# A change to a kernel

A Trainium2 kernel in raw Bass. Each change is traced through the code before it is run; then its result is given, and at the end why.

## The inputs

From the reference program:

~~~python
kernel_name = 'mk_dlrm_tower_d1_rec_r8_8f63c8'
~~~

The reference program's inputs, by name, type and shape:

~~~text
r_dense_features: float32 [2048, 128]
ids: int32 [2048, 26]
tbl_0: float32 [1250, 128]
tbl_1: float32 [1000, 128]
tbl_2: float32 [1250, 128]
tbl_3: float32 [12500, 128]
tbl_4: float32 [1250, 128]
tbl_5: float32 [1000, 128]
tbl_6: float32 [125000, 128]
tbl_7: float32 [1000, 128]
tbl_8: float32 [1250, 128]
tbl_9: float32 [1000, 128]
tbl_10: float32 [12500, 128]
tbl_11: float32 [1250, 128]
tbl_12: float32 [1250, 128]
tbl_13: float32 [1250, 128]
tbl_14: float32 [1250, 128]
tbl_15: float32 [1250, 128]
tbl_16: float32 [1250, 128]
tbl_17: float32 [1000, 128]
tbl_18: float32 [1250, 128]
tbl_19: float32 [1250, 128]
tbl_20: float32 [1000, 128]
tbl_21: float32 [1250, 128]
tbl_22: float32 [1000, 128]
tbl_23: float32 [12500, 128]
tbl_24: float32 [1000, 128]
tbl_25: float32 [1000, 128]
W_top1: float32 [607, 512]
b_top1: float32 [512]
W_top2: float32 [512, 256]
b_top2: float32 [256]
W_top3: float32 [256, 1]
~~~

## The kernel

This version passes the check below.

~~~python
from contextlib import ExitStack
import numpy as np
import concourse.bass as bass
from concourse import mybir
F32, F32R, I32 = mybir.dt.float32, mybir.dt.float32r, mybir.dt.int32
ALU = mybir.AluOpType
RELU = mybir.ActivationFunctionType.Relu
P = 128
BATCH, D, FEATURES = 2048, 128, 26
TILES = BATCH // P
PER_BLOCK = 4
BLOCKS = TILES // PER_BLOCK
LAST = BLOCKS - 1
COLS = PER_BLOCK * P
PER_HALF = 2
HALF_COLS = PER_HALF * P
VECTORS = FEATURES + 1
REACH = (VECTORS - 1) // 2
PAIRS = VECTORS * REACH
H1, H2 = 512, 256
LAYER1, LAYER2 = H1 // P, H2 // P
LOOKED_UP = {0: 1250, 1: 1000, 5: 1000, 7: 1000, 9: 1000, 17: 1000, 20: 1000, 22: 1000, 24: 1000, 25: 1000}
LOOK_FEATURES = list(LOOKED_UP)
ROW_FEATURES = [f for f in range(FEATURES) if f not in LOOKED_UP]
N_ROW, N_LOOK = len(ROW_FEATURES), len(LOOK_FEATURES)
LOOKS = BLOCKS * N_LOOK
SLOT_VECTORS = [0] + [f + 1 for f in ROW_FEATURES] + [f + 1 for f in LOOK_FEATURES]
LOOK_SLOT = 1 + N_ROW
ROWS_K = 125
ROWS_SPRAY = ROWS_K - ROWS_K % 16
CHUNKS = [LOOKED_UP[f] // ROWS_K for f in LOOK_FEATURES]
TABLE_PLACES = 4
HOT_PLACES = 20
ID_PLACES = 3
LOOK_PLACES = 15
SPLIT_AHEAD = 2
HIGH, LOW = range(2)
IN_GROUP = 4
N_GROUPS = N_ROW // IN_GROUP
IN_QUAD = 4
QUADS = P // IN_QUAD
SPAN = P // IN_QUAD
PER_BANK = 16
FILLS = QUADS // PER_BANK
WRAPPED = VECTORS + REACH
F_PER_K = P // REACH
K_PAIRS = F_PER_K * REACH
K_TILES = 1 + PAIRS // K_PAIRS
PAIR_SLICES = K_TILES - 1
STORES = 2
PAIR_LOADS = PAIR_SLICES * IN_QUAD
WEIGHT_LOADS = 7
SHORT_BANKS, LOOK_BANKS, OUT_BANKS = N_GROUPS, 2, 2
UNITS = [(m, 0, COLS) for m in range(LAST)] + [(LAST, 0, HALF_COLS), (LAST, HALF_COLS, HALF_COLS + P),
                                               (LAST, HALF_COLS + P, COLS)]
STORED = [(t, PER_HALF) for t in range(0, TILES - PER_HALF, PER_HALF)] + [(TILES - 2, 1), (TILES - 1, 1)]
OUTS = LAYER1 + LAYER2 + 1
FIRST, SECOND, THIRD = range(LAYER1), range(LAYER1, LAYER1 + LAYER2), LAYER1 + LAYER2
HALVES_AFTER = [6, 5, 5, 4]
FIRST_MOVES = [(0, 8), (8, N_LOOK)]
LOOKS_BEFORE_TURN = 4
def halves(s):
    c = CHUNKS[s % N_LOOK]
    return [range(c // 2), range(c // 2, c)]
def chunks_before(s):
    return s // N_LOOK * sum(CHUNKS) + sum(CHUNKS[:s % N_LOOK])
HALF_ENDS = [chunks_before(s) + part[-1] + 1 for s in range(LOOKS) for part in halves(s)]
def look_steps(half):
    s, h = divmod(half, 2)
    part = list(halves(s)[h])
    return [("look", s, part[:2]), ("look", s, part[2:])]
def out_steps(v):
    return ([("product", v, i, k) for i in FIRST for k in range(K_TILES)]
            + [("product", v, i, k) for i in SECOND for k in range(LAYER1)] + [("third", v)])
def matmuls(step):
    return 2 * len(step[2]) if step[0] == "look" else 2
def merge(looks, outs, spread):
    at = [(spread * (i + 0.5) / len(looks), 0, i) for i in range(len(looks))]
    at += [((i + 0.5) / len(outs), 1, i) for i in range(len(outs))]
    return [(looks, outs)[which][i] for _, which, i in sorted(at)]
def work_after(t):
    m, u = divmod(t, PER_BLOCK)
    if m == LAST:
        half = out_steps(LAST)
        return [out_steps(LAST - 1)[:12], out_steps(LAST - 1)[12:-1], half[:6],
                half[6:] + out_steps(LAST + 1) + out_steps(LAST + 2)][u]
    first = (m + 1) * 2 * N_LOOK + sum(HALVES_AFTER[:u])
    looks = [step for half in range(first, first + HALVES_AFTER[u]) for step in look_steps(half)]
    outs = out_steps(m - 1)[6 * u:6 * u + 6] if m > 0 else []
    return merge(looks, outs, 0.8 if u == PER_BLOCK - 1 else 1.0)
def steps_after(t):
    ahead = [("turn", t + 1, g) for g in range(N_GROUPS) if t + 1 < TILES]
    m, u = divmod(t, PER_BLOCK)
    if m > 1 and u == 0:
        ahead = out_steps(m - 2)[-1:] + ahead
    if t == TILES - 2:
        ahead = ahead + out_steps(LAST - 1)[-1:]
    return ahead + work_after(t)
STEPS = [steps_after(t) for t in range(TILES)]
START = [step for half in range(2 * N_LOOK) for step in look_steps(half)]
START[4 * LOOKS_BEFORE_TURN:4 * LOOKS_BEFORE_TURN] = [("turn", 0, g) for g in range(N_GROUPS)]
def done_in(steps):
    ends = []
    for step in steps:
        if step[0] == "turn":
            ends.append(step)
        elif step[0] == "look" and step[2][-1] == CHUNKS[step[1] % N_LOOK] - 1:
            ends.append(("look", step[1]))
        elif step[0] == "third":
            ends.append(("out", step[1], THIRD))
        elif step[0] == "product" and step[3] == (K_TILES if step[2] in FIRST else LAYER1) - 1:
            ends.append(("out", step[1], step[2]))
    return ends
ENDS = [done_in(steps) for steps in STEPS]
def looks_in(t):
    return [end[1] for end in ENDS[t] if end[0] == "look"]
def moves_by(t):
    return sum(len(move_parts(tile)) for tile in range(t + 1))
def move_parts(t):
    m, u = divmod(t, PER_BLOCK)
    wrap = -m * N_LOOK % LOOK_PLACES
    parts = FIRST_MOVES if u == 0 else [(0, N_LOOK)]
    cut = []
    for a, b in parts:
        cut += [(a, wrap), (wrap, b)] if a < wrap < b else [(a, b)]
    return cut
def out_number(v, i):
    return v * OUTS + i
def part_of(t):
    h = next(h for h, (first, tiles) in enumerate(STORED) if first <= t < first + tiles)
    return h, t - STORED[h][0]
def unit_parts(v):
    return [h for h, (first, _) in enumerate(STORED) if unit_of(first)[0] == v]
def unit_of(t):
    m, u = divmod(t, PER_BLOCK)
    v = next(v for v, (of, a, b) in enumerate(UNITS) if of == m and a <= u * P < b)
    return v, u - UNITS[v][1] // P
def unit_tiles(v):
    return (UNITS[v][2] - UNITS[v][1]) // P
def pair_rows():
    at = {}
    for a in range(VECTORS):
        for b in range(a + 1, VECTORS):
            at[a, b] = D + len(at)
    rows = []
    for f in range(VECTORS):
        for k in range(1, REACH + 1):
            pair = SLOT_VECTORS[f], SLOT_VECTORS[(f + k) % VECTORS]
            rows.append(at[min(pair), max(pair)])
    return rows
def build(nc, dense, ids, ids_by_feature, tables, W1, b1, W2, b2, W3, y):
    with ExitStack() as ctx:
        def sb(name, shape, dt=F32):
            return ctx.enter_context(nc.sbuf_tensor(name, shape, dt))
        def sem(name):
            return ctx.enter_context(nc.semaphore(name))
        def bank(name):
            return ctx.enter_context(nc.psum_tensor(name, [P, 512], F32))
        all_ids = sb("all_ids", [P, TILES, N_ROW], I32)
        spread_ids = sb("spread_ids", [P, ID_PLACES, COLS], I32)
        rows = sb("rows", [P, 2, N_ROW, D])
        whole_table, low_table, high_table = [], [], []
        for i in range(TABLE_PLACES):
            shape = [P, max(CHUNKS[s % N_LOOK] for s in range(i, LOOKS, TABLE_PLACES)), D]
            with nc.sbuf_tensor(f"whole_table{i}", shape, F32) as whole:
                pass
            whole_table.append(whole)
            low_table.append(sb(f"low_table{i}", shape, F32R))
            high_table.append(sb(f"high_table{i}", shape, F32R))
        table_parts = [high_table, low_table]
        one_hot = sb("one_hot", [P, HOT_PLACES, COLS], F32R)
        chunk_row = {c: sb(f"chunk_row{c}", [P, c]) for c in sorted(set(CHUNKS))}
        identity = sb("identity", [P, P])
        looked_up = sb("looked_up", [P, LOOK_PLACES, COLS])
        all_combined = sb("all_combined", [P, P * VECTORS + SPAN - VECTORS])
        combined = all_combined[:, 0:P * VECTORS].rearrange("d (p v) -> d p v", v=VECTORS)
        all_dots = sb("all_dots", [P, 2, VECTORS * PER_HALF * QUADS])
        dense_cols = sb("dense_cols", [P, 2, COLS])
        pairs = sb("pairs", [P, PAIR_SLICES, COLS])
        with nc.sbuf_tensor("w1_again", [P, H1], F32) as w1_again:
            pass
        hidden1 = sb("hidden1", [P, LAYER1, COLS])
        hidden2 = sb("hidden2", [P, LAYER2, PER_BLOCK, P])
        w1 = sb("w1", [P, K_TILES, H1])
        w2 = sb("w2", [P, LAYER1, H2])
        w3 = sb("w3", [P, LAYER2])
        bias1 = sb("bias1", [P, LAYER1])
        bias2 = sb("bias2", [P, LAYER2])
        y_sb = sb("y_sb", [P, TILES])
        block_scratch = [nc.dram_tensor(f"block_scratch{i}", (P, WRAPPED, PER_HALF * QUADS), F32).ap() for i in range(2)]
        last_scratch = [nc.dram_tensor(f"last_scratch{i}", (P, WRAPPED, STORED[2 * LAST + i][1] * QUADS), F32).ap()
                        for i in range(len(STORED) - 2 * LAST)]
        short_bank = [bank(f"short_bank{i}") for i in range(SHORT_BANKS)]
        look_bank = [bank(f"look_bank{i}") for i in range(LOOK_BANKS)]
        out_bank = [bank(f"out_bank{i}") for i in range(OUT_BANKS)]
        ids_loaded = sem("ids_loaded")
        spread_loaded = [sem(f"spread_loaded{i}") for i in range(ID_PLACES)]
        table_loaded = [sem(f"table_loaded{i}") for i in range(TABLE_PLACES)]
        table_high = sem("table_high")
        table_split = sem("table_split")
        weights_loaded = sem("weights_loaded")
        weights_folded = sem("weights_folded")
        identity_cleared = sem("identity_cleared")
        constants_ready = sem("constants_ready")
        gathered = [[sem(f"gathered{i}_{g}") for g in range(N_GROUPS)] for i in range(2)]
        dense_loaded = [sem(f"dense_loaded{i}") for i in range(2)]
        one_hot_ready = sem("one_hot_ready")
        half_done = sem("half_done")
        look_copied = sem("look_copied")
        look_moved = sem("look_moved")
        turned_done = sem("turned_done")
        even_copied = sem("even_copied")
        odd_copied = sem("odd_copied")
        dense_copied = sem("dense_copied")
        dots_done = sem("dots_done")
        dots_copied = sem("dots_copied")
        out_done = sem("out_done")
        out_copied = sem("out_copied")
        late_copied = sem("late_copied")
        scratch_stored = [sem(f"scratch_stored{i}") for i in range(5)]
        pairs_loaded = [sem(f"pairs_loaded{i}") for i in range(4)]
        y_stored = sem("y_stored")
        block = ctx.enter_context(nc.Block())
        ids_by_tile = ids.rearrange("(p t) f -> p t f", t=TILES)
        def fill_bank(b):
            return short_bank[N_GROUPS - FILLS + b]
        def group_views(t, g):
            slot = 1 + g * IN_GROUP
            return (combined[:, :, slot:slot + IN_GROUP],
                    short_bank[g][:].rearrange("d (s p) -> d p s", s=IN_GROUP))
        def landed(t, g):
            return gathered[t % 2][g], (t // 2 + 1) * 16 * IN_GROUP
        def part_stored(h):
            if h < 2 * LAST:
                return scratch_stored[h % 2], STORES * 16 * (h // 2 + 1)
            return scratch_stored[2 + h - 2 * LAST], STORES * 16
        def loaded(v):
            return pairs_loaded[max(0, v - LAST + 1)], PAIR_LOADS * len(unit_parts(v)) * 16 * (v + 1 if v < LAST else 1)
        def copied(n):
            return (out_copied, n + 1) if n < LAST * OUTS else (late_copied, n + 1 - LAST * OUTS)
        def dots_of(h):
            first, tiles = STORED[h]
            at = first % PER_HALF * VECTORS * QUADS
            return all_dots[:, first // PER_HALF % 2, at:at + VECTORS * tiles * QUADS].rearrange(
                "p (c q) -> p c q", c=VECTORS)
        def scratch_of(h):
            return block_scratch[h % 2] if h < 2 * LAST else last_scratch[h - 2 * LAST]
        def store_dots(h):
            to, of = scratch_of(h), dots_of(h)
            return [(to[:, 1:VECTORS, :], of[:, 1:VECTORS, :]), (to[:, VECTORS:WRAPPED, :], of[:, 0:REACH, :])]
        def load_pairs(v, h, k, j):
            first, tiles = STORED[h]
            u = first - UNITS[v][0] * PER_BLOCK - UNITS[v][1] // P
            to = pairs[0:K_PAIRS, k, UNITS[v][1]:UNITS[v][2]].rearrange("p (j q) -> p j q", j=IN_QUAD)
            step = WRAPPED + 1
            at = step * F_PER_K * k + 1
            of = scratch_of(h)[j * SPAN:(j + 1) * SPAN].rearrange("f g q -> (f g) q")[at:at + step * F_PER_K]
            of = of.rearrange("(f k) q -> f k q", k=step)[:, 0:REACH]
            return to[:, j, u * QUADS:(u + tiles) * QUADS], of
        def bias_and_place(v, i):
            m, a, b = UNITS[v]
            of = out_bank[out_number(v, i) % OUT_BANKS]
            if i in FIRST:
                return bias1[:, i:i + 1], hidden1[:, i, a:b], of[:, 0:b - a]
            o = i - LAYER1
            return (bias2[:, o:o + 1],
                    hidden2[:, o, a // P:b // P, :].rearrange("h u (i j) -> h j u i", j=IN_QUAD),
                    of[:, 0:b - a].rearrange("h (j u i) -> h j u i", j=IN_QUAD, u=unit_tiles(v)))
        def result_and_place(v):
            m, a, b = UNITS[v]
            return (y_sb[:, m * PER_BLOCK + a // P:m * PER_BLOCK + b // P],
                    out_bank[out_number(v, THIRD) % OUT_BANKS][:, a // P:b // P])
        @block.sync
        def _(sp):
            def load_dense(m):
                if m > 1:
                    sp.wait_ge(out_done, out_number(m - 2, LAYER1))
                    sp.wait_ge(dense_copied, (m - 1) * PER_BLOCK)
                sp.dma_start(dense_cols[:, m % 2, :], dense[:, m * COLS:(m + 1) * COLS]).then_inc(dense_loaded[m % 2], 16)
            def load_ids(s):
                m, n = divmod(s, N_LOOK)
                i = s % ID_PLACES
                sp.dma_start(spread_ids[:, i, :], ids_by_feature[m:m + 1, n, :].to_broadcast([P, COLS])).then_inc(
                    spread_loaded[i], 16)
            def load_table(s):
                n, i = s % N_LOOK, s % TABLE_PLACES
                t = tables[LOOK_FEATURES[n]].rearrange("(p c) d -> p c d", c=CHUNKS[n])
                for a, b in ((0, ROWS_SPRAY), (ROWS_SPRAY, ROWS_K)):
                    sp.dma_start(whole_table[i][a:b, 0:CHUNKS[n], :], t[a:b]).then_inc(table_loaded[i], 16)
            def load_ahead(s):
                if s + ID_PLACES < LOOKS:
                    sp.wait_ge(one_hot_ready, 2 * (s + 1))
                    load_ids(s + ID_PLACES)
                if s + TABLE_PLACES < LOOKS:
                    sp.wait_ge(half_done, 2 * (s + 1))
                    load_table(s + TABLE_PLACES)
            def load_weights():
                sp.dma_start(w1[:, 0, :], W1[0:D, :]).then_inc(weights_loaded, 16)
                sp.dma_start(w1_again[:], W1[D + PAIRS:D + PAIRS + D, :]).then_inc(weights_loaded, 16)
                sp.dma_start(w1[0:K_PAIRS, 1:K_TILES, :],
                             W1[D:D + PAIRS, :].rearrange("(k p) n -> p k n", p=K_PAIRS)).then_inc(weights_loaded, 16)
                sp.dma_start(w2[:], W2.rearrange("(k p) n -> p k n", p=P)).then_inc(weights_loaded, 16)
                with nc.allow_non_contiguous_dma(reason="a few hundred words of biases, once"):
                    sp.dma_start(w3[:], W3.rearrange("(k p) o -> p (k o)", p=P)).then_inc(weights_loaded, 16)
                    sp.dma_start(bias1[:], b1.rearrange("(k p) -> p k", p=P)).then_inc(weights_loaded, 16)
                    sp.dma_start(bias2[:], b2.rearrange("(k p) -> p k", p=P)).then_inc(weights_loaded, 16)
            def store_part(h, stores):
                sp.wait_ge(dots_copied, sum(STORED[h]) * FILLS)
                if h > 1 and h % 2 == 0 and h < 2 * LAST:
                    sp.wait_ge(*loaded(h // 2 - 1))
                for to, of in store_dots(h)[0:stores]:
                    sp.dma_start(to, of).then_inc(part_stored(h)[0], 16)
            def load_part(h, samples):
                v = unit_of(STORED[h][0])[0]
                sp.wait_ge(*part_stored(h))
                if v > 0:
                    sp.wait_ge(out_done, out_number(UNITS[v][0] - 1, LAYER1))
                for j in samples:
                    for k in range(PAIR_SLICES):
                        to, of = load_pairs(v, h, k, j)
                        sp.dma_start(to, of).then_inc(loaded(v)[0], 16)
            sp.dma_start(all_ids[:], ids_by_tile).then_inc(ids_loaded, 16)
            for s in range(ID_PLACES):
                load_ids(s)
                load_table(s)
            for s in range(ID_PLACES, TABLE_PLACES):
                load_table(s)
            load_dense(0)
            load_dense(1)
            for s in range(N_LOOK):
                load_ahead(s)
            load_weights()
            for t in range(TILES):
                m, u = divmod(t, PER_BLOCK)
                looks = looks_in(t)
                last = t == TILES - 1
                ends = [h for h, part in enumerate(STORED) if t + 1 == sum(part)]
                for h in ends:
                    if h % 2 == 1 and h < 2 * LAST:
                        load_part(h - 1, range(IN_QUAD))
                    store_part(h, 1 if last else STORES)
                for s in looks[:1]:
                    load_ahead(s)
                for h in ends:
                    if h % 2 == 1 or h >= 2 * LAST:
                        load_part(h, range(IN_QUAD // 2) if last else range(IN_QUAD))
                for s in looks[1:]:
                    load_ahead(s)
                if u == PER_BLOCK - 2 and m > 0 and m + 1 < BLOCKS:
                    load_dense(m + 1)
            sp.wait_ge(*copied(LAST * OUTS - 1))
            sp.wait_ge(*copied(len(UNITS) * OUTS - 1))
            sp.dma_start(y.rearrange("(p t) o -> p (t o)", t=TILES), y_sb[:]).then_inc(y_stored, 16)
            sp.wait_ge(y_stored, 16)
        @block.gpsimd
        def _(pool):
            def gather(t):
                for slot in range(N_ROW):
                    nc.gpsimd.indirect_dma_start(
                        rows[:, t % 2, slot, :], None, tables[ROW_FEATURES[slot]][:, :],
                        bass.IndirectOffsetOnAxis(ap=all_ids[:, t, slot:slot + 1], axis=0)).then_inc(
                            gathered[t % 2][slot // IN_GROUP], 16)
            nc.gpsimd.memset(identity[:], 0.0).then_inc(identity_cleared, 1)
            nc.gpsimd.memset(all_combined[:, P * VECTORS:], 0.0).then_inc(constants_ready, 1)
            for c in chunk_row:
                nc.gpsimd.iota(chunk_row[c][:], pattern=[[1, c]], base=0, channel_multiplier=c,
                               allow_small_or_imprecise_dtypes=True).then_inc(constants_ready, 1)
            pool.wait_ge(identity_cleared, 1)
            nc.gpsimd.affine_select(out=identity[:], in_=identity[:], compare_op=ALU.not_equal, fill=1.0, base=0,
                                    pattern=[[-1, P]], channel_multiplier=1).then_inc(constants_ready, 1)
            pool.wait_ge(ids_loaded, 16)
            gather(0)
            gather(1)
            for t in range(TILES - 2):
                pool.wait_ge(turned_done, (t + 1) * N_GROUPS)
                gather(t + 2)
        @block.tensor
        def _(pe):
            def look_up(s, chunks):
                c_all = CHUNKS[s % N_LOOK]
                if chunks[0] == 0:
                    if s >= LOOK_BANKS:
                        pe.wait_ge(look_copied, s - LOOK_BANKS + 1)
                    pe.wait_ge(table_split, s + 1)
                h = int(chunks[0] >= c_all // 2)
                pe.wait_ge(one_hot_ready, 2 * s + h + 1)
                for c in chunks:
                    for part in (HIGH, LOW):
                        last = nc.tensor.matmul(look_bank[s % LOOK_BANKS][:], table_parts[part][s % TABLE_PLACES][0:ROWS_K, c, :],
                                                one_hot[0:ROWS_K, (chunks_before(s) + c) % HOT_PLACES, :],
                                                start=(c == 0 and part == HIGH), stop=(c == c_all - 1 and part == LOW))
                if chunks[-1] in (c_all // 2 - 1, c_all - 1):
                    last.then_inc(half_done, 1)
            def out_use(v, i):
                return out_bank[out_number(v, i) % OUT_BANKS]
            def wait_for_bank(v, i):
                if out_number(v, i) >= OUT_BANKS:
                    pe.wait_ge(*copied(out_number(v, i) - OUT_BANKS))
            def product(v, i, k):
                m, a, b = UNITS[v]
                if k == 0:
                    wait_for_bank(v, i)
                if i in FIRST:
                    if i == 0 and k == 0:
                        pe.wait_ge(weights_folded, 1)
                        pe.wait_ge(dense_loaded[m % 2], (m // 2 + 1) * 16)
                    if i == 0 and k == 1:
                        pe.wait_ge(*loaded(v))
                    rows_k, last_k = (P if k == 0 else K_PAIRS), K_TILES - 1
                    weight = w1[0:rows_k, k, i * P:(i + 1) * P]
                    of = dense_cols[:, m % 2, a:b] if k == 0 else pairs[0:K_PAIRS, k - 1, a:b]
                else:
                    o, last_k = i - LAYER1, LAYER1 - 1
                    pe.wait_ge(*copied(out_number(v, k)))
                    weight, of = w2[:, k, o * P:(o + 1) * P], hidden1[:, k, a:b]
                last = nc.tensor.matmul(out_use(v, i)[:, 0:b - a], weight, of, start=(k == 0), stop=(k == last_k))
                if k == last_k:
                    last.then_inc(out_done, 1)
            def third(v):
                m, a, b = UNITS[v]
                wait_for_bank(v, THIRD)
                pe.wait_ge(*copied(out_number(v, THIRD) - 1))
                for u in range(a // P, b // P):
                    for k in range(LAYER2):
                        last = nc.tensor.matmul(out_use(v, THIRD)[:, u:u + 1], hidden2[:, k, u, :], w3[:, k:k + 1],
                                                start=(k == 0), stop=(k == LAYER2 - 1))
                last.then_inc(out_done, 1)
            def turn_group(t, g):
                if t > 0 and g >= N_GROUPS - FILLS:
                    pe.wait_ge(dots_copied, t * FILLS - N_GROUPS + g + 1)
                if t == 0 and g == 0:
                    pe.wait_ge(constants_ready, 2 + len(chunk_row))
                pe.wait_ge(*landed(t, g))
                for q in range(IN_GROUP):
                    last = nc.tensor.transpose(short_bank[g][:, q * P:(q + 1) * P], rows[:, t % 2, g * IN_GROUP + q, :],
                                               identity[:])
                last.then_inc(turned_done, 1)
            def dot_tile(t):
                pe.wait_ge(even_copied, (t + 1) * N_GROUPS // 2)
                pe.wait_ge(odd_copied, (t + 1) * N_GROUPS // 2)
                pe.wait_ge(dense_copied, t + 1)
                pe.wait_ge(look_moved, moves_by(t))
                for b in range(FILLS):
                    for q in range(PER_BANK):
                        for j in range(IN_QUAD):
                            at = ((b * PER_BANK + q) * IN_QUAD + j) * VECTORS
                            last = nc.tensor.matmul(fill_bank(b)[j * SPAN:(j + 1) * SPAN, q * VECTORS:(q + 1) * VECTORS],
                                                    all_combined[:, at:at + SPAN], all_combined[:, at:at + VECTORS],
                                                    start=True, stop=True)
                    last.then_inc(dots_done, 1)
            def work(steps):
                for kind, *of in steps:
                    if kind == "look":
                        look_up(*of)
                    elif kind == "product":
                        product(*of)
                    elif kind == "third":
                        third(*of)
                    else:
                        turn_group(*of)
            work(START)
            for t in range(TILES):
                dot_tile(t)
                work(STEPS[t])
        @block.scalar
        def _(act):
            def high_part(s):
                if s >= LOOKS:
                    return
                i, c = s % TABLE_PLACES, CHUNKS[s % N_LOOK]
                if s >= TABLE_PLACES:
                    act.wait_ge(half_done, 2 * (s - TABLE_PLACES + 1))
                act.wait_ge(table_loaded[i], (s // TABLE_PLACES + 1) * 32)
                nc.scalar.copy(high_table[i][0:ROWS_K, 0:c, :], whole_table[i][0:ROWS_K, 0:c, :]).then_inc(table_high, 1)
            def copy_look(s):
                if s >= LOOK_PLACES:
                    act.wait_ge(look_moved, moves_by((s - LOOK_PLACES) // N_LOOK * PER_BLOCK + PER_BLOCK - 1))
                act.wait_ge(half_done, 2 * (s + 1))
                nc.scalar.copy(looked_up[:, s % LOOK_PLACES, :], look_bank[s % LOOK_BANKS][:]).then_inc(look_copied, 1)
            def wait_for_tile(t):
                if t > 0:
                    act.wait_ge(dots_done, t * FILLS)
            def move_looks(t, of_part):
                m, u = divmod(t, PER_BLOCK)
                for a, b in move_parts(t):
                    if u == 0 and not of_part[0] <= a < of_part[1]:
                        continue
                    s = m * N_LOOK + a
                    act.wait_ge(look_copied, m * N_LOOK + b)
                    wait_for_tile(t)
                    place = s % LOOK_PLACES
                    nc.scalar.copy(combined[:, :, LOOK_SLOT + a:LOOK_SLOT + b],
                                   looked_up[:, place:place + b - a, u * P:(u + 1) * P].rearrange("d n p -> d p n")).then_inc(
                                       look_moved, 1)
            def copy_dense(t):
                m, u = divmod(t, PER_BLOCK)
                v, place = unit_of(t)
                _, a, b = UNITS[v]
                act.wait_ge(dense_loaded[m % 2], (m // 2 + 1) * 16)
                wait_for_tile(t)
                nc.scalar.copy(
                    combined[:, :, 0].rearrange("d (i j) -> d j i", j=IN_QUAD),
                    dense_cols[:, m % 2, a:b].rearrange("d (j u i) -> d u j i", j=IN_QUAD, u=unit_tiles(v))[:, place]).then_inc(
                        dense_copied, 1)
            def copy_group(t, g):
                act.wait_ge(turned_done, t * N_GROUPS + g + 1)
                wait_for_tile(t)
                to, of = group_views(t, g)
                nc.scalar.copy(to, of).then_inc(odd_copied, 1)
            def copy_dots(t, b):
                h, place = part_of(t)
                if h > 1 and place == 0 and b == 0:
                    act.wait_ge(*part_stored(min(h - 2, 2 * LAST - 1)))
                act.wait_ge(dots_done, t * FILLS + b + 1)
                at = place * QUADS + b * PER_BANK
                nc.scalar.copy(dots_of(h)[:, :, at:at + PER_BANK],
                               fill_bank(b)[:, 0:PER_BANK * VECTORS].rearrange("p (q c) -> p c q", q=PER_BANK)).then_inc(
                                   dots_copied, 1)
            def copy_out(v, i):
                if (v, i) == (0, 0):
                    act.wait_ge(weights_loaded, WEIGHT_LOADS * 16)
                act.wait_ge(out_done, out_number(v, i) + 1)
                if i == THIRD:
                    to, of = result_and_place(v)
                    nc.scalar.copy(to, of).then_inc(out_copied, 1)
                else:
                    bias, to, of = bias_and_place(v, i)
                    nc.scalar.activation(to, of, RELU, bias=bias).then_inc(out_copied, 1)
            def copy_ends(ends):
                for kind, *of in ends:
                    if kind == "turn":
                        t, g = of
                        if g % 2 == 1:
                            copy_group(t, g)
                        if g == N_GROUPS - 1 and t > 0:
                            move_looks(t, FIRST_MOVES[0])
                    elif kind == "look":
                        s, = of
                        copy_look(s)
                        m, n = divmod(s, N_LOOK)
                        if m == 0 and n == FIRST_MOVES[0][1] - 1:
                            move_looks(0, FIRST_MOVES[0])
                        if n == N_LOOK - 1:
                            move_looks(m * PER_BLOCK, FIRST_MOVES[1])
                        high_part(s + SPLIT_AHEAD)
                    elif of[0] < LAST:
                        copy_out(*of)
            for s in range(SPLIT_AHEAD):
                high_part(s)
            start = done_in(START)
            copy_ends(start[:LOOKS_BEFORE_TURN])
            copy_dense(0)
            copy_ends(start[LOOKS_BEFORE_TURN:])
            for t in range(TILES):
                for b in range(FILLS):
                    copy_dots(t, b)
                if t + 1 < TILES:
                    copy_dense(t + 1)
                    copy_ends(ENDS[t])
            v, h = len(UNITS) - 1, len(STORED) - 1
            act.wait_ge(dots_copied, TILES * FILLS)
            to, of = store_dots(h)[1]
            nc.scalar.dma_start(to, of).then_inc(part_stored(h)[0], 16)
            act.wait_ge(*part_stored(h))
            act.wait_ge(out_done, out_number(LAST - 1, LAYER1))
            for j in range(IN_QUAD // 2, IN_QUAD):
                for k in range(PAIR_SLICES):
                    to, of = load_pairs(v, h, k, j)
                    nc.scalar.dma_start(to, of).then_inc(loaded(v)[0], 16)
        @block.vector
        def _(dve):
            def split_table(s):
                i, c = s % TABLE_PLACES, CHUNKS[s % N_LOOK]
                dve.wait_ge(table_high, s + 1)
                nc.vector.tensor_tensor(low_table[i][0:ROWS_K, 0:c, :], whole_table[i][0:ROWS_K, 0:c, :],
                                        high_table[i][0:ROWS_K, 0:c, :], ALU.subtract).then_inc(table_split, 1)
            def make_half(half):
                s, h = divmod(half, 2)
                c_all = CHUNKS[s % N_LOOK]
                if h == 0:
                    dve.wait_ge(spread_loaded[s % ID_PLACES], (s // ID_PLACES + 1) * 16)
                if HALF_ENDS[half] > HOT_PLACES:
                    last_read = HALF_ENDS[half] - 1 - HOT_PLACES
                    dve.wait_ge(half_done, 1 + next(i for i, end in enumerate(HALF_ENDS) if last_read < end))
                for c in halves(s)[h]:
                    to, of = one_hot[:, (chunks_before(s) + c) % HOT_PLACES, :], spread_ids[:, s % ID_PLACES, :]
                    row = chunk_row[c_all][:, c:c + 1]
                    if s < N_LOOK:
                        last = nc.vector.tensor_scalar(to, of, row, None, ALU.is_equal)
                    else:
                        last = nc.vector.tensor_tensor(to, of, row.to_broadcast([P, COLS]), ALU.is_equal)
                last.then_inc(one_hot_ready, 1)
                if h == 1:
                    split_table(s)
            def copy_group(t, g):
                dve.wait_ge(turned_done, t * N_GROUPS + g + 1)
                if t > 0:
                    dve.wait_ge(dots_done, t * FILLS)
                to, of = group_views(t, g)
                nc.vector.tensor_copy(to, of).then_inc(even_copied, 1)
            def copy_out(v, i):
                dve.wait_ge(out_done, out_number(v, i) + 1)
                if i == THIRD:
                    to, of = result_and_place(v)
                    nc.vector.tensor_copy(to, of).then_inc(late_copied, 1)
                else:
                    bias, to, of = bias_and_place(v, i)
                    nc.vector.tensor_scalar(to, of, bias, 0.0, ALU.add, ALU.max).then_inc(late_copied, 1)
            def make(made, count):
                for half in range(made, min(made + count, 2 * LOOKS)):
                    make_half(half)
                return min(made + count, 2 * LOOKS)
            dve.wait_ge(constants_ready, 2 + len(chunk_row))
            made = make(0, 2 * LOOKS_BEFORE_TURN + 2)
            for g in range(0, N_GROUPS, 2):
                copy_group(0, g)
            made = make(made, 2 * N_LOOK - made + 4)
            dve.wait_ge(weights_loaded, WEIGHT_LOADS * 16)
            nc.vector.tensor_tensor(w1[:, 0, :], w1[:, 0, :], w1_again[:], ALU.add).then_inc(weights_folded, 1)
            for t in range(LAST * PER_BLOCK):
                for g in range(0, N_GROUPS, 2):
                    copy_group(t + 1, g)
                made = make(made, HALVES_AFTER[t % PER_BLOCK])
            for t in range(LAST * PER_BLOCK, TILES):
                if t + 1 < TILES:
                    for g in range(0, N_GROUPS, 2):
                        copy_group(t + 1, g)
                for kind, *of in ENDS[t]:
                    if kind == "out" and of[0] >= LAST:
                        copy_out(*of)
_INS = (['r_dense_features', 'ids'] + [f'tbl_{i}' for i in range(FEATURES)]
        + ['W_top1', 'b_top1', 'W_top2', 'b_top2', 'W_top3'])
def kernel(**inputs):
    import concourse.bacc as bacc
    from concourse.bass_utils import run_bass_kernel_spmd as run
    nc = bacc.Bacc("TRN2", target_bir_lowering=False, num_devices=1)
    order = list(range(D)) + pair_rows() + list(range(D + PAIRS, D + PAIRS + D))
    arrays, args = {}, {}
    for name in _INS:
        a = np.asarray(inputs[name])
        if name == 'W_top1':
            a = a[np.array(order)]
        if name == 'ids':
            a = a[:, ROW_FEATURES]
        if name == 'r_dense_features':
            a = a.reshape(QUADS, IN_QUAD, TILES, D)
            columns = []
            for m, first, last in UNITS:
                t = a[:, :, m * PER_BLOCK + first // P:m * PER_BLOCK + last // P, :]
                columns.append(t.transpose(3, 1, 2, 0).reshape(D, last - first))
            a = np.concatenate(columns, axis=1)
        a = np.ascontiguousarray(a)
        arrays["in_" + name] = a
        args[name] = nc.dram_tensor("in_" + name, a.shape, mybir.dt.from_np(a.dtype), kind="ExternalInput").ap()
    a = np.asarray(inputs['ids'])[:, LOOK_FEATURES].reshape(P, BLOCKS, PER_BLOCK, N_LOOK)
    a = np.ascontiguousarray(a.transpose(1, 3, 2, 0).reshape(BLOCKS, N_LOOK, COLS))
    arrays["in_ids_by_feature"] = a
    by_feature = nc.dram_tensor("in_ids_by_feature", a.shape, mybir.dt.from_np(a.dtype), kind="ExternalInput").ap()
    y = nc.dram_tensor("out_y", (BATCH, 1), F32, kind="ExternalOutput").ap()
    build(nc, args['r_dense_features'], args['ids'], by_feature, [args[f'tbl_{i}'] for i in range(FEATURES)],
          args['W_top1'], args['b_top1'], args['W_top2'], args['b_top2'], args['W_top3'], y)
    return run(nc, [arrays], core_ids=[0]).results[0]["out_y"]
~~~

## The check

Each version is built for the chip and then run in the instruction-level simulator with its race detector on. The run must end, and the outputs must be finite and agree with the reference within bounds. A version can fail by a data race, a semaphore race, a deadlock, NaN or inf, wrong values, a read of memory that it has not written, or a refusal by the build. The simulator fills memory that was never written with NaN and refuses most reads of bytes that still belong to an earlier tile. The race detector takes semaphore waits and drains, with what follows from them, as order. Queue order serves between TensorE's matmuls and transposes, except in the row-tile case below; on another engine it does not order a compute instruction's write after an earlier compute instruction's read, whatever the distance. It also counts as data races, when nothing orders them, two engines on one PSUM bank and 32-partition quadrant, reads included; two matmuls from different row tiles of one tiling mode into one bank and quadrant; and two Pool instructions in which different Q7 cores both read or both write the same 16 partitions, the cores being counted from each operand's start partition. A wait on an engine's compute instruction covers its earlier compute instructions. Most reads of SBUF or PSUM bytes last written under another tensor's name are refused, padding included.

## Change 1, to the kernel above

~~~diff
--- before.py
+++ after.py
@@ -32,7 +32,7 @@
 TABLE_PLACES = 4
 HOT_PLACES = 20
 ID_PLACES = 3
-LOOK_PLACES = 15
+LOOK_PLACES = 17
 SPLIT_AHEAD = 2
 HIGH, LOW = range(2)
 IN_GROUP = 4
@@ -57,6 +57,8 @@
 OUTS = LAYER1 + LAYER2 + 1
 FIRST, SECOND, THIRD = range(LAYER1), range(LAYER1, LAYER1 + LAYER2), LAYER1 + LAYER2
 HALVES_AFTER = [6, 5, 5, 4]
+DOT_PIECES = 4
+STEPS_BETWEEN = 2
 FIRST_MOVES = [(0, 8), (8, N_LOOK)]
 LOOKS_BEFORE_TURN = 4
 def halves(s):
@@ -81,22 +83,31 @@
 def work_after(t):
     m, u = divmod(t, PER_BLOCK)
     if m == LAST:
-        half = out_steps(LAST)
-        return [out_steps(LAST - 1)[:12], out_steps(LAST - 1)[12:-1], half[:6],
-                half[6:] + out_steps(LAST + 1) + out_steps(LAST + 2)][u]
+        half, one, two = out_steps(LAST), out_steps(LAST + 1), out_steps(LAST + 2)
+        return [out_steps(LAST - 1)[:12], out_steps(LAST - 1)[12:], half[:6],
+                half[6:-1] + one[:2] + half[-1:] + one[2:-1] + two[:2] + one[-1:] + two[2:]][u]
     first = (m + 1) * 2 * N_LOOK + sum(HALVES_AFTER[:u])
     looks = [step for half in range(first, first + HALVES_AFTER[u]) for step in look_steps(half)]
     outs = out_steps(m - 1)[6 * u:6 * u + 6] if m > 0 else []
-    return merge(looks, outs, 0.8 if u == PER_BLOCK - 1 else 1.0)
-def steps_after(t):
-    ahead = [("turn", t + 1, g) for g in range(N_GROUPS) if t + 1 < TILES]
+    if u > 0:
+        return merge(looks, outs, 0.8 if u == PER_BLOCK - 1 else 1.0)
+    beside = (DOT_PIECES - 1) * STEPS_BETWEEN
+    return looks[:beside] + merge(looks[beside:], outs, 1.0)
+def steps_of(t):
     m, u = divmod(t, PER_BLOCK)
+    work = work_after(t)
+    between = 0 if m == LAST and u % 2 == 0 else STEPS_BETWEEN
+    steps = []
+    for piece in range(DOT_PIECES):
+        steps.append(("dots", t, piece))
+        if piece < DOT_PIECES - 1:
+            steps += work[:between]
+            work = work[between:]
     if m > 1 and u == 0:
-        ahead = out_steps(m - 2)[-1:] + ahead
-    if t == TILES - 2:
-        ahead = ahead + out_steps(LAST - 1)[-1:]
-    return ahead + work_after(t)
-STEPS = [steps_after(t) for t in range(TILES)]
+        steps += out_steps(m - 2)[-1:]
+    steps += [("turn", t + 1, g) for g in range(N_GROUPS) if t + 1 < TILES]
+    return steps + work
+STEPS = [steps_of(t) for t in range(TILES)]
 START = [step for half in range(2 * N_LOOK) for step in look_steps(half)]
 START[4 * LOOKS_BEFORE_TURN:4 * LOOKS_BEFORE_TURN] = [("turn", 0, g) for g in range(N_GROUPS)]
 def done_in(steps):
@@ -104,6 +115,10 @@
     for step in steps:
         if step[0] == "turn":
             ends.append(step)
+        elif step[0] == "dots":
+            fill, rest = divmod(step[2] + 1, DOT_PIECES // FILLS)
+            if rest == 0:
+                ends.append(("dots", step[1], fill - 1))
         elif step[0] == "look" and step[2][-1] == CHUNKS[step[1] % N_LOOK] - 1:
             ends.append(("look", step[1]))
         elif step[0] == "third":
@@ -435,18 +450,21 @@
                     last = nc.tensor.transpose(short_bank[g][:, q * P:(q + 1) * P], rows[:, t % 2, g * IN_GROUP + q, :],
                                                identity[:])
                 last.then_inc(turned_done, 1)
-            def dot_tile(t):
-                pe.wait_ge(even_copied, (t + 1) * N_GROUPS // 2)
-                pe.wait_ge(odd_copied, (t + 1) * N_GROUPS // 2)
-                pe.wait_ge(dense_copied, t + 1)
-                pe.wait_ge(look_moved, moves_by(t))
-                for b in range(FILLS):
-                    for q in range(PER_BANK):
-                        for j in range(IN_QUAD):
-                            at = ((b * PER_BANK + q) * IN_QUAD + j) * VECTORS
-                            last = nc.tensor.matmul(fill_bank(b)[j * SPAN:(j + 1) * SPAN, q * VECTORS:(q + 1) * VECTORS],
-                                                    all_combined[:, at:at + SPAN], all_combined[:, at:at + VECTORS],
-                                                    start=True, stop=True)
+            def dot_piece(t, piece):
+                if piece == 0:
+                    pe.wait_ge(even_copied, (t + 1) * N_GROUPS // 2)
+                    pe.wait_ge(odd_copied, (t + 1) * N_GROUPS // 2)
+                    pe.wait_ge(dense_copied, t + 1)
+                    pe.wait_ge(look_moved, moves_by(t))
+                quads = QUADS // DOT_PIECES
+                for quad in range(piece * quads, (piece + 1) * quads):
+                    b, q = divmod(quad, PER_BANK)
+                    for j in range(IN_QUAD):
+                        at = (quad * IN_QUAD + j) * VECTORS
+                        last = nc.tensor.matmul(fill_bank(b)[j * SPAN:(j + 1) * SPAN, q * VECTORS:(q + 1) * VECTORS],
+                                                all_combined[:, at:at + SPAN], all_combined[:, at:at + VECTORS],
+                                                start=True, stop=True)
+                if (piece + 1) * quads % PER_BANK == 0:
                     last.then_inc(dots_done, 1)
             def work(steps):
                 for kind, *of in steps:
@@ -456,11 +474,12 @@
                         product(*of)
                     elif kind == "third":
                         third(*of)
+                    elif kind == "dots":
+                        dot_piece(*of)
                     else:
                         turn_group(*of)
             work(START)
             for t in range(TILES):
-                dot_tile(t)
                 work(STEPS[t])
         @block.scalar
         def _(act):
@@ -528,7 +547,12 @@
                     nc.scalar.activation(to, of, RELU, bias=bias).then_inc(out_copied, 1)
             def copy_ends(ends):
                 for kind, *of in ends:
-                    if kind == "turn":
+                    if kind == "dots":
+                        t, b = of
+                        copy_dots(t, b)
+                        if b == FILLS - 1 and t + 1 < TILES:
+                            copy_dense(t + 1)
+                    elif kind == "turn":
                         t, g = of
                         if g % 2 == 1:
                             copy_group(t, g)
@@ -552,11 +576,7 @@
             copy_dense(0)
             copy_ends(start[LOOKS_BEFORE_TURN:])
             for t in range(TILES):
-                for b in range(FILLS):
-                    copy_dots(t, b)
-                if t + 1 < TILES:
-                    copy_dense(t + 1)
-                    copy_ends(ENDS[t])
+                copy_ends(ENDS[t])
             v, h = len(UNITS) - 1, len(STORED) - 1
             act.wait_ge(dots_copied, TILES * FILLS)
             to, of = store_dots(h)[1]
@@ -622,11 +642,10 @@
                     copy_group(t + 1, g)
                 made = make(made, HALVES_AFTER[t % PER_BLOCK])
             for t in range(LAST * PER_BLOCK, TILES):
-                if t + 1 < TILES:
-                    for g in range(0, N_GROUPS, 2):
-                        copy_group(t + 1, g)
                 for kind, *of in ENDS[t]:
-                    if kind == "out" and of[0] >= LAST:
+                    if kind == "turn" and of[1] % 2 == 0:
+                        copy_group(*of)
+                    elif kind == "out" and of[0] >= LAST:
                         copy_out(*of)
 _INS = (['r_dense_features', 'ids'] + [f'tbl_{i}' for i in range(FEATURES)]
         + ['W_top1', 'b_top1', 'W_top2', 'b_top2', 'W_top3'])
~~~

### Trace

1. Hunks in order.
- `LOOK_PLACES` 15 to 17: size of `looked_up`, cuts in `move_parts`, the wait in `copy_look`.
- `DOT_PIECES`, `STEPS_BETWEEN`: new constants.
- `work_after`: reorders the last block's output steps and keeps the first 6 looks pure at u = 0.
- `steps_of` replaces `steps_after`: dots become 4 steps, with work between them and before the turns.
- `done_in`: emits ("dots", t, fill).
- `dot_piece` replaces `dot_tile`: fill banks 2 and 3, `dots_done`.
- `work`: dispatches dots; the `dot_tile` call goes.
- ScalarE: `copy_dots` and `copy_dense` move into `copy_ends`; `ENDS[15]` is now walked.
- VectorE, t = 12..15: follows `ENDS` order for turns and outputs.

2. Space. Bytes per partition: all_ids 1024, spread_ids 6144, rows 16384, low and high tables 36864, one_hot 40960, chunk rows 72, identity 512, looked_up 17*2048 = 34816, all_combined 13844, all_dots 13824, dense_cols 4096, pairs 6144, hidden1 8192, hidden2 4096, w1 8192, w2 4096, small ones 96. The total is 199356. The Trainium skill's SBUF page gives about 208 KiB (212992) usable, so over 13 KB remain. `whole_table` and `w1_again` are released before later tensors and add nothing.

3. Does any move straddle place 17? `wrap = -m * N_LOOK % LOOK_PLACES` gives 0, 7, 14, 4. For m = 1 the parts are (0,7),(7,8),(8,10) at u = 0 and (0,7),(7,10) later: s = 10 uses places 10..16, s = 17 starts at 0. For m = 2, places 3..12 are uncut. For m = 3 the cut at 4 gives places 13..16, then 0 onward. `FIRST_MOVES[0]` catches a = 0 and 7 (or 4), and a = 8 goes with the second call. `moves_by` counts the same list.

4. Can `copy_look` wait for a move later on its own queue? s = 17 needs `moves_by(3)`. In STEPS[2] the halves are 31..35; the six steps among the dots are halves 31, 32, 33 (s = 15, 16). The turns of tile 3 follow, whose g = 3 end performs `move_looks(3, ...)`, and only then halves 34, 35 (s = 17). In STEPS[6] and STEPS[10] only four look steps precede the turns, so s = 27 and 37 also come after the moves of tiles 7 and 11. s = 16 has no wait, s = 26 needs block 0, s = 36 block 1. Seventeen places are just enough.

5. `move_looks(4, FIRST_MOVES[0])` in STEPS[3] needs `look_copied` 18, that is s = 17, copied in STEPS[2]. The second part runs at s = 19, half 39, after the turns; its `wait_for_tile(4)` needs dots_done 8, reached by then.

6. One-hot supply: looks now run before the turns, while VectorE copies groups before making halves. `made` is 24 before t = 0. STEPS[0] needs halves 20, 21, 22 before its turns. After t = 0 `made` is 30, and STEPS[1] needs 26..28; then 35 against 31..33; 40 against 36..38; 44 against 40..42. The margin holds at each period. Making halves 24..29 needs half_done 25 at most and table_high 15, from look 12 in STEPS[0].

7. Could SP, now behind looks at odd tiles, starve them? At t = 1 `store_part(0)` waits for dots_copied 4 before `load_ahead(13)`. Before the final dot piece only s = 13 ends; its `high_part(15)` needs the table from `load_ahead(11)`, issued at t = 0. At t = 3, s = 18 wants table 20, from `load_ahead(16)` at t = 2. At t = 7, s = 28 wants table 30, from `load_ahead(26)` at t = 6. The ids of the halves made are likewise loaded in the previous trip. `load_part(2)` at t = 7 needs out_done 4, which STEPS[6] gives (indices 12..17 include the last FIRST product). No cycle.

8. Dot pieces. Eight quads each: pieces 0, 1 fill bank 2; pieces 2, 3 fill bank 3. The increment condition `(piece + 1) * quads % PER_BANK == 0` holds after pieces 1 and 3, so two per tile. `done_in` gives fills 0 and 1 at the same points. All four removed `dot_tile` waits stand at piece 0. Those copy waits also cover the earlier readers of banks 2 and 3. The intervening matmuls write look or out banks, eight banks in all, so neither a ScalarE read of a fill bank nor an open group is disturbed.

9. Writers of `combined` during pieces: `copy_dense(t + 1)` runs after ("dots", t, 1) and `wait_for_tile` requires (t+1)*2; moves and both group copies have the same wait. Turns with g = 2, 3 still wait for dots_copied 2t+1 and 2t+2.

10. Output order. At t = 8 and 12, `third` of the older unit is appended after the dots; with m = 2 the beside steps are looks only, and at t = 12 `between` is 0, so no product of the next unit overtakes it. STEPS[13] holds out_steps(2)[12:] including its third; previously that third stood in t = 14. The 25 steps are covered once.

11. Does t = 15 break numbering? product(4,0,0..1) precedes third(3): number 28, bank 0, against 27, bank 1. The product ends later in `one[2:-1]`, so out_done 28 is third(3) and 29 the product. Waits are copied(26) for both, and copied(25), all earlier ends. product(5,0), number 35, bank 1, and third(4), number 34, bank 0, repeat this. `loaded(4)` depends on dots of tile 14 and out_done 18, not on third(3). `loaded(5)` depends on dots_copied 32 and the final ScalarE store, which no late output blocks on ScalarE's own queue because v >= LAST is skipped there.

12. VectorE at t = 12..15: `ENDS` holds turns for t+1 in g order, then outputs; copies of g = 0, 2 match. product(3,2,0) in STEPS[15] waits for late_copied 1, made from ENDS[14]. ScalarE and VectorE still divide at unit LAST, so no semaphore gains another writer.

13. Reuse of buffers: hidden1 for unit 3 is written after out_done 22, beyond unit 2's SECOND reads. pairs is rewritten after out_done 18, past unit 2's FIRST products. all_dots keeps its `part_stored` wait inside `copy_dots`, with the needed store always in an earlier SP trip (tile 8 needs the store of t = 5).

14. Weighing: no fault is met. The riskiest new access is the `looked_up` overwrite at s = 17 against tile 3's move, closed by `act.wait_ge(look_moved, ...)` with the move ahead in `ENDS[2]`. The forecast is that the version builds, ends and agrees with the reference.

Verdict before the run: it passes the check (chance of passing: 88 in 100).

### Result

The version passed the check. It also gave the right result on a Trainium2 chip.

## Why change 1 passed

A near version deadlocked:

~~~text
DeadlockException: Deadlock detected!
simulate(): machine quiescent with 5 timeline(s) still parked — deadlock:
  Core 0: ACT waits for an instruction of its own.
  Core 0: ACT is stuck at I-4973 (EventSemaphore, just before kernel.py:498): look_moved (Sem127) is 4 and must be >= 5. ACT I-4999 (TensorCopy, kernel.py:511) would add 1, but comes 17 instructions after this wait, on the same engine; 19 more instructions would add to it.
[cut]
~~~

From that version to this one:

~~~diff
--- before.py
+++ after.py
@@ -33,5 +33,5 @@
 HOT_PLACES = 20
 ID_PLACES = 3
-LOOK_PLACES = 15
+LOOK_PLACES = 17
 SPLIT_AHEAD = 2
 HIGH, LOW = range(2)
~~~

`copy_look` waits for `moves_by((s - LOOK_PLACES) // N_LOOK * PER_BLOCK + PER_BLOCK - 1)`, the last move of the block whose place it overwrites, and that move is issued on the same ScalarE queue. The rule comes from the code: the move must stand earlier in ScalarE's order than the copy.

In the passing kernel `steps_after` put the turns ahead of `work_after(t)`, so `move_looks(3, ...)` came before STEPS[2]'s looks and 15 places were enough. Now `steps_of` places six steps between the dot pieces, ahead of the turns. In STEPS[2] those are halves 31 to 33, so s = 15 and s = 16 end before `move_looks(3, ...)`.

With 15 places, s = 15 needs `moves_by(3)` = 2+1+1+1 = 5, while tiles 0 to 2 have made 4. The message says this: `look_moved` is 4 and must be >= 5, and the increment comes 17 instructions later on ACT. The message does not name s; s = 15 is likely from the counts.

With `LOOK_PLACES = 17`, s = 15 and 16 carry no wait. The first wait for block 0 is at s = 17, half 35, after the turns. Blocks 1 and 2 repeat it at s = 27 and 37. By the same count 16 places would stop at s = 16 (not run).

The trace in hindsight. Step 4 decided it: it asked whether `copy_look` could wait for a later move on its own queue and placed s = 15 and 16 before the turns and s = 17 after. "Seventeen places are just enough" agrees with the near version, which stopped at 15 places.

Step 12 is loose on one point: `ENDS[12]` and `ENDS[13]` also hold an output of unit 1 and one of unit 2 ahead of the turns, and VectorE skips both because they are below LAST. No step's conclusion proved false. The recount gives 199356 bytes, wraps 0, 7, 14 and 4, made counts 24, 30, 35, 40 and 44, and output numbers 27, 28, 34 and 35, as written.

The pass settles in the simulator the doubts of steps 7 and 11 about cycles through SP and the late outputs. No step rested on left-out lines.

To carry over. When work is moved ahead of the step that frees a ring's slots, count how many ring writes now precede that step on the same queue. Check that the ring is deep enough that none of them waits for it.
